# A change to a kernel

A Trainium2 kernel in raw Bass. Each change is traced through the code before it is run; then its result is given, and at the end why.

## The inputs

From the reference program:

~~~python
kernel_name = 'mk_xattn_seq_d4_seqx_r8_91b437'
~~~

The reference program's inputs, by name, type and shape:

~~~text
x: float32 [32, 64, 128]
ctx_1024: float32 [32, 64, 128]
mask_SxS2_ik0: int32 [64, 64]
mask_Bx1x1xS2_if1: int32 [32, 1, 1, 64]
mask_Bx1xSxS2_ff0: float32 [32, 1, 64, 64]
L0_xattn_Wq: float32 [128, 128]
L0_xattn_bq: float32 [128]
L0_xattn_Wk: float32 [128, 128]
L0_xattn_bk: float32 [128]
L0_xattn_Wv: float32 [128, 128]
L0_xattn_bv: float32 [128]
L0_xattn_Wo: float32 [128, 128]
L0_xattn_bo: float32 [128]
L0_xattn_ln_gamma: float32 [128]
L0_xattn_ln_beta: float32 [128]
L1_xattn_self_wq: float32 [128, 128]
L1_xattn_self_bq: float32 [128]
L1_xattn_self_wk: float32 [128, 128]
L1_xattn_self_bk: float32 [128]
L1_xattn_self_wv: float32 [128, 128]
L1_xattn_self_bv: float32 [128]
L1_xattn_self_wo: float32 [128, 128]
L1_xattn_self_bo: float32 [128]
L1_xattn_cross_wq: float32 [128, 128]
L1_xattn_cross_bq: float32 [128]
L1_xattn_cross_wk: float32 [128, 128]
L1_xattn_cross_bk: float32 [128]
L1_xattn_cross_wv: float32 [128, 128]
L1_xattn_cross_bv: float32 [128]
L1_xattn_cross_wo: float32 [128, 128]
L1_xattn_cross_bo: float32 [128]
L1_xattn_ff_w1: float32 [128, 512]
L1_xattn_ff_b1: float32 [512]
L1_xattn_ff_w2: float32 [512, 128]
L1_xattn_ff_b2: float32 [128]
L1_xattn_n1_g: float32 [128]
L1_xattn_n1_b: float32 [128]
L1_xattn_n2_g: float32 [128]
L1_xattn_n2_b: float32 [128]
L1_xattn_n3_g: float32 [128]
L1_xattn_n3_b: float32 [128]
L2_xattn_Wt: float32 [128, 128]
L2_xattn_bt: float32 [128]
L2_xattn_Wv: float32 [128, 128]
L2_xattn_bv: float32 [128]
L2_xattn_Wg: float32 [128, 256]
L2_xattn_bg: float32 [128]
L2_xattn_gamma: float32 [128]
L2_xattn_beta: float32 [128]
L3_xattn_ln1_w: float32 [128]
L3_xattn_ln2_w: float32 [128]
L3_xattn_Wq: float32 [128, 1024]
L3_xattn_Wk: float32 [128, 256]
L3_xattn_Wv: float32 [128, 256]
L3_xattn_Wo: float32 [1024, 128]
L3_xattn_Wgate: float32 [128, 512]
L3_xattn_Wup: float32 [128, 512]
L3_xattn_Wdown: float32 [512, 128]
~~~

## The kernel

This version passes the check below. Parts that the changes do not touch are left out, as marked.

~~~python
from contextlib import ExitStack
import numpy as np
import concourse.bass as bass
from concourse import mybir
F32 = mybir.dt.float32
BF16 = mybir.dt.bfloat16
I32 = mybir.dt.int32
ALU = mybir.AluOpType
ACT = mybir.ActivationFunctionType
AX = mybir.AxisListType
B, S, D = 32, 64, 128
H, DH = 16, 8
GB = 4
GT = GB * S
NG = B // GB
# ... lines 16 to 20 left out
FT = FF // 128
NKV, HD3 = 4, 64
NQ3 = H // 2
MASKED = -float(2 ** 60)
LN_EPS, RMS_EPS, Q_EPS = 1e-5, 1e-6, 1e-5
RMS_SCALE = D ** -0.5
SC8 = float(DH) ** -0.5
CV = {n: i for i, n in enumerate(
    ["g0", "b0"] + [f"{k}{p}" for p in range(NPH) for k in ("bq", "bk")] + [f"b1_{i}" for i in range(FT)]
    + ["bt", "bvis", "bg", "ln1", "ln2"] + [f"hm{c}" for c in range(4)])}
RV = {n: i for i, n in enumerate(["bo0", "bo1", "bo2", "b2", "g1", "be1", "g2", "be2", "g3", "be3", "g4", "be4", "bv0", "bv1", "bv2"])}
BV = RV["bv0"]
C_ID, C_E2, C_SA, C_SB, C_S2, C_ROPEQ, C_COS, C_SIN, C_END = 0, 128, 256, 384, 512, 640, 768, 832, 896
NSEL = 5
NK3 = NKV * HD3
RG = 4
VIS = 8
WARM = 10
S_BANK, PT_BANK, A_BANK, N_BANK, SUM_BANK = (0, 1, 2, 3), (4, 5), 6, 7, 5
# ... lines 40 to 45 stand in the diff
    c[p, C_ID + p] = 1.0
    for col in range(128):
        c[p % S == col % S, C_E2 + col] = 1.0
        c[p % 32 == col % S, C_SA + col] = 1.0
        c[p % 32 == col % S - 32, C_SB + col] = 1.0
        c[p % 32 == col // S, C_S2 + col] = 1.0
    inv = (np.float32(1.0) / np.float32(10000.0) ** (np.arange(0, HD3, 2, dtype=np.float32) / np.float32(HD3)))
    ang = np.arange(S, dtype=np.float32)[:, None] * inv[None, :].astype(np.float32)
    ang = np.concatenate([ang, ang], -1)
    cos, sin = np.cos(ang).T.astype(np.float32), np.sin(ang).T.astype(np.float32)
    sin = np.concatenate([-sin[:HD3 // 2], sin[HD3 // 2:]], 0)
    c[:, C_ROPEQ:C_ROPEQ + 2 * S] = np.tile(np.concatenate([cos, -sin], 1), (2, 1)) * np.float32(HD3 ** -0.5)
    c[:, C_COS:C_COS + HD3] = np.concatenate([cos.T, cos.T], 0)
    c[:, C_SIN:C_SIN + HD3] = np.concatenate([sin.T, sin.T], 0)
    return c
def build(nc, dr, out):
    with ExitStack() as ctx:
# ... lines 63 to 69 left out
        k3 = wide[:, 4096:7168].rearrange("p (g c a k) -> p g c a k", g=KEPT, c=2, a=2)
# ... lines 71 to 82 left out
        q3 = [[t.rearrange("p (c m q) -> p c m q", c=2, m=4) for t in half]
              for half in ((wide[:, 0:2048], ctx_tok[:, :, :].rearrange("p n d -> p (n d)")),
                           (blocks[:, 1024:3072], q3x[:, :]))]
        kcs = sb("kcs", [128, TG, NK3])
# ... lines 87 to 98 left out
        wv3 = sb("wv3", [128, NKV * HD3])
# ... lines 100 to 166 left out
        kc = sb("kc", [128, TG, NK3])
        ks = wa[:, :, :, :].rearrange("p a b c -> p (a b c)")[:, FT * GT:FT * GT + TG * NK3]\
# ... lines 169 to 179 left out
        rsm = sb("rsm", [128, 2, TG])
        ps = ctx.enter_context(nc.psum_tensor("ps", [128, 8, 512], F32))
        ident = cst[:, C_ID:C_ID + 128]
        N, QSUM = ps[:, N_BANK, :], ps[:, SUM_BANK, :]
        def a_bank(w):
            return ps[:, N_BANK if w == 1 else A_BANK, :]
        def col(name):
            i = CV[name]
            return cv[:, i:i + 1]
        head_masks = cv[:, CV["hm0"]:CV["hm0"] + 4]
        def row(name, n=TG):
            return rv[:, RV[name], :].unsqueeze(1).to_broadcast([128, n, D])
        names = """ld_x0 ld_x1 ld_x ld_small ld_cst ld_bv ld_rv ld_w0 ld_wa ld_ctx0 ld_ctx ld_w ld_m ld_w3 cst_bf quant q_sum q_abs q_gam q_gc ones_set eps_set pz
            ln0_mv ln0_ve ln0_nm ln0_c ln0_s ln0_r ln0 mc_set m_bias
            pe_in act_in pe_qk act_q act_k pool_k act_rk pe_v dve_v pe_s dve_max pe_sm act_exp pe_pt act_pt pe_pv dve_ot
            dve_rc dve_atok dve_at pe_o pool_res dve_y dve_st dve_mv dve_ve pool_r pool_yn pool_yg pool_x
# ... lines 196 to 209 stand in the diff
            (("s0", 0), ("s1", 0), ("l_in", 2), ("s0", 1), ("s1", 1), ("in", 1), ("k", 2), ("v", 2), ("l_text", 2),
             ("t0", 0), ("q0", 1), ("q1", 1), ("t1", 0), ("l_gate", 2)),
# ... lines 212 to 218 stand in the diff
        LAST = (("s0", 0), ("s1", 0), ("m_in", -1), ("pv0", -1), ("pv1", -1), ("mg0", -1), ("mu0", -1), ("out", -1),
                ("mg1", -1), ("t0", 0), ("t1", 0), ("mu1", -1))
# ... lines 221 to 227 stand in the diff
        RAMP = (("q0", 0), ("q1", 0), ("q2", 0), ("q3", 0))
        PER_UNIT = {"s0": "s3a", "s1": "s3a", "t0": "t3e", "t1": "t3e", "pv0": "pv3e", "pv1": "pv3e"}
        UNITS = (*PER_UNIT, "out", "n_in", "ng", "nu", "nd")
        BY_ACT = ("in", "l_in", "l_text", "l_gate", "l_back", "k", "kt", "ks", "v", "m_in", "n_in")
        def half(r, h):
            steps = LAST if (r, h) == (NG - 1, 1) else (OPENING if r == 0 else SECOND if r == 1 else HALVES)[h]
            uses = [(what, 2 * r + h + d if what in UNITS else r + d) for what, d in steps]
            return [(what, i) for what, i in uses if 0 <= i < (2 * NG if what in UNITS else NG)]
        order = [*EARLY, *RAMP, *(use for r in ROUNDS for h in range(2) for use in half(r, h)), *CLOSING]
        NEARLY = len(EARLY)
        slot = {use: n for n, use in enumerate(order)}
        def filled(what, g):
            return sum(w not in PER_UNIT for w, _ in order[:slot[what, g] + 1])
        def ring_bank(n):
            return (4, 7)[n % 2] if n < NEARLY else RING3[(n - NEARLY) % len(RING3)]
# ... lines 243 to 246 left out
        def released(what, i):
            if what in PER_UNIT:
                return sm[PER_UNIT[what]], 2 * i + int(what[-1]) + 1
            mine = what in BY_ACT
            return (sm["a_use" if mine else "d_use"],
                    sum(w not in PER_UNIT and (w in BY_ACT) == mine for w, _ in order[:slot[what, i] + 1]))
# ... lines 253 to 259 left out
        def _(eng):
            x_v = dr["x_tok"].rearrange("(n p) d -> p n d", p=128)
            wa_v = wa[:, :, :, :].rearrange("p a b c -> p (a b c)")
            eng.dma_start(wa_v[:, 0:4 * 128], dr["wa"][:, 0:4 * 128]).then_inc(sm["ld_w0"], 16)
            eng.dma_start(x_all[:, 0:TG, :], x_v[:, 0:TG, :]).then_inc(sm["ld_x0"], 16)
            eng.dma_start(ctx_t[:, 0:2 * GT], dr["ctx_t"][:, 0:2 * GT]).then_inc(sm["ld_ctx0"], 16)
            eng.dma_start(x_all[:, TG:2 * TG, :], x_v[:, TG:2 * TG, :]).then_inc(sm["ld_x1"], 16)
            eng.dma_start(rv[:, BV:, :].rearrange("p a b -> p (a b)"), dr["rv"][:, BV * D:].partition_broadcast(128))\
               .then_inc(sm["ld_bv"], 16)
            eng.dma_start(x_all[:, 2 * TG:NT, :], x_v[:, 2 * TG:NT, :]).then_inc(sm["ld_x"], 16)
            eng.dma_start(ctx_t[:, 2 * GT:], dr["ctx_t"][:, 2 * GT:]).then_inc(sm["ld_ctx"], 16)
            eng.dma_start(rv[:, 0:BV, :].rearrange("p a b -> p (a b)"), dr["rv"][:, 0:BV * D].partition_broadcast(128))\
               .then_inc(sm["ld_rv"], 16)
            eng.dma_start(wa_v[:, 4 * 128:], dr["wa"][:, 4 * 128:]).then_inc(sm["ld_wa"], 16)
            eng.dma_start(cst[:, 128:], dr["cst"][:, 128:]).then_inc(sm["ld_cst"], 16)
            eng.wait_ge(sm["mc_set"], 1)
            for r in range(RG):
                eng.dma_start(mself[32 * r:32 * r + 32, :, :], dr["mask_self"].rearrange("(s r) k -> r s k", s=2))\
                   .then_inc(sm["ld_m"], 16)
                eng.dma_start(mcross[32 * r:32 * r + 2, :, :], dr["mask_cross"].rearrange("(n b) k -> b n k", b=2))\
                   .then_inc(sm["ld_m"], 16)
            eng.dma_start(w1[:, :], dr["w1"]).then_inc(sm["ld_w"], 16)
            eng.dma_start(w2[:, :, :], dr["w2"].rearrange("(t p) n -> p t n", p=128)).then_inc(sm["ld_w"], 16)
            eng.dma_start(wl2[:, :, :].rearrange("p a b -> p (a b)"), dr["wl2"]).then_inc(sm["ld_w"], 16)
            m3_src = dr["mask_l3"].rearrange("b q k -> q b k")
            for half in range(2):
                eng.dma_start(m3[half * S:(half + 1) * S, :, :], m3_src).then_inc(sm["ld_w3"], 16)
            eng.dma_start(ctx_tok[:, :, :], dr["ctx_tok"].rearrange("(n p) d -> p n d", p=128)).then_inc(sm["ld_w3"], 16)
            for t, n in ((wq3[:, :, :].rearrange("p a b -> p (a b)"), "wq3"),
                         (wk3[:, :], "wk3"),
                         (wv3[:, :], "wv3"), (wo3[:, :, :].rearrange("p a b -> p (a b)"), "wo3"),
                         (wg3[:, :, :].rearrange("p a b -> p (a b)"), "wg3"),
# ... lines 292 to 301 stand in the diff
            eng.wait_ge(sm["st_out"], 16 * (NG + 1))
        LD_W3 = 16 * 9
        LD_M = 16 * 2 * RG
        @block.tensor
        def _(pe):
            mm = nc.tensor.matmul
            pe.wait_ge(sm["ones_set"], 1)
            for i in range(WARM):
                if i == WARM - 4:
                    pe.wait_ge(sm["q_abs"], 1)
                    mm(QSUM[:, 0:4], ones[:, :], qs[:, :], start=True, stop=True).then_inc(sm["q_sum"], 1)
                mm(ps[:, S_BANK[i % 4], 0:128], ones[:, :], ones[:, :], start=True, stop=True)
            pe.wait_ge(sm["ld_small"], 32)
            def transposes_in(w):
                ph, g = divmod(w, NG)
                if ph == 0:
# ... lines 318 to 508 left out
            weigh_values(NW - 1)
            mlp_up(0)
            project_out(NW - 2)
            mlp_in(1)
            mlp_up(1)
            mlp_in(2)
            mlp_down(0)
            project_out(NW - 1)
            def part_in(what, g):
                if what == "in":
                    pe.wait_ge(sm["h_n"], g + 1)
                    src = [hn[:, g % 2, i, :] for i in range(TG)]
                elif what == "m_in":
                    pe.wait_ge(sm["m_n"], g + 1)
                    src = [hm[:, g % 2, i, :] for i in range(TG)]
                elif what in ("kt", "ks"):
# ... lines 525 to 531 stand in the diff
                    src = [x_all[:, TG * g + i, :] for i in range(TG)]
                else:
                    pe.wait_ge(sm["g_f"], g + 1)
                    src = [fus[:, g % 2, i * 128:i * 128 + 128] for i in range(TG)]
                bank = bank_of(what, g)
                for i, a in enumerate(src):
                    ins = nc.tensor.transpose(bank[:, i * 128:i * 128 + 128], a, ident)
                return ins
            def part_q(g, i):
                if i == 0:
                    pe.wait_ge(*released("in", g))
                for j in range(2):
                    ins = mm(bank_of(f"q{i}", g)[:, j * GT:j * GT + GT], wq3[:, 2 * i + j, :], hn_t[:, g % 2, :],
                             start=True, stop=True, skip_group_check=True)
                return ins
            def part_kv(what, g):
                pe.wait_ge(sm["w_ln"], 2)
# ... lines 549 to 553 left out
            def part_out(n):
                g, u = divmod(n, TG)
                pe.wait_ge(sm["pv3e"], 2 * (n + 1))
# ... lines 557 to 560 left out
            def part_text(g):
                pe.wait_ge(*released("l_in", g))
                return mm(bank_of("l_text", g)[:, 0:GT], wl2[:, 0, :], xl_t[:, g % 2, :], start=True, stop=True)
            def part_gate(g):
                pe.wait_ge(*released("l_text", g))
# ... lines 566 to 571 left out
            def part_gate_up(g, j, i):
                if (j, i) == (0, 0):
                    pe.wait_ge(*released("m_in", g))
# ... lines 575 to 582 left out
            def token_gate_up(what, n):
                pe.wait_ge(*released("n_in", n))
# ... lines 585 to 588 left out
            def token_down(n):
                pe.wait_ge(*released("nu", n))
# ... lines 591 to 594 left out
            def part_down(g):
                pe.wait_ge(*released("mu1", g))
# ... lines 597 to 601 left out
            def take_bank(what, i):
                n = slot[what, i]
                bank = ring_bank(n)
                if before(n) is not None:
                    pe.wait_ge(*released(*order[before(n)]))
# ... lines 607 to 618 left out
            def fill(what, g):
                take_bank(what, g)
                if what in ("in", "m_in", "kt", "ks", "l_in", "l_back"):
# ... lines 622 to 628 left out
                elif what == "l_text":
# ... lines 630 to 634 left out
                elif what == "n_in":
                    ins = token_in(g)
                elif what == "nd":
                    ins = token_down(g)
                elif what in ("ng", "nu"):
                    ins = token_gate_up(what, g)
                else:
                    ins = part_gate_up(g, "gu".index(what[1]), int(what[2]))
                ins.then_inc(sm["p_use"], 1)
            def scores3(n):
                g, u = divmod(n, TG)
                gs = g % 2
                banks = [bank_of("s0", n), bank_of("s1", n)]
                for j in range(2):
                    take_bank(f"s{j}", n)
                toks = [slice((2 * u + b) * S, (2 * u + b) * S + S) for b in range(2)]
# ... lines 651 to 657 stand in the diff
                        for i in range(2):
                            for b in range(2):
                                cols = slice(((2 * a + i) * 2 + b) * S, ((2 * a + i) * 2 + b) * S + S)
                                for h in range(2):
                                    for j in range(2):
                                        rows = slice(j * S, j * S + S)
                                        ins = mm(banks[j][h * S:h * S + S, cols], q3[gs][a][rows, c, 2 * i + h, toks[b]],
                                                 k3[rows, g % KEPT, c, a, toks[b]],
                                                 start=(a, c, i, b) == (0, 0, 0, 0), stop=True, skip_group_check=True)
                ins.then_inc(sm["s3"], 1)
            def transpose3(t):
                take_bank(f"t{t % 2}", t // 2)
                pe.wait_ge(sm["s3n"], t + 1)
                bank = bank_of(f"t{t % 2}", t // 2)
                for c in range(4):
                    ins = nc.tensor.transpose(bank[:, c * 128:c * 128 + 128], probs[:, t % 2, c * 128:c * 128 + 128], ident)
                ins.then_inc(sm["t3"], 1)
            def values3(n):
                g, u = divmod(n, TG)
                take_bank("pv0", n)
                take_bank("pv1", n)
                pe.wait_ge(sm["t3e"], 2 * n + 2)
                if u == 0:
                    pe.wait_ge(*released("v", g))
                for a in range(2):
                    for j in range(2):
                        for b in range(2):
                            rows = slice(b * S, b * S + S)
                            ins = mm(bank_of(f"pv{b}", n)[j * S:j * S + S, a * 256:a * 256 + 256],
                                     v3[g % KEPT][rows, u, (2 * a + j) * HD3:(2 * a + j) * HD3 + HD3],
                                     probs_t[rows, j, a * 256:a * 256 + 256], start=True, stop=True, skip_group_check=True)
                ins.then_inc(sm["pv3"], 1)
            def use_bank(what, i):
                if what == "s0":
                    scores3(i)
                elif what == "pv0":
# ... lines 694 to 698 left out
            for g in range(2, NG):
                mlp_up(g)
                for use in EARLY_A.get(g, ()):
# ... lines 702 to 710 left out
            for r in ROUNDS:
                for h in range(2):
                    for use in half(r, h):
# ... lines 714 to 717 left out
        def _(act):
# ... lines 719 to 796 left out
            def scale_weights():
                act.wait_ge(sm["ld_w3"], LD_W3)
                for wt in (wk3, wv3):
                    A_(wt[:, :], wt[:, :], ACT.Copy, scale=col("ln1")).then_inc(sm["w_ln"], 1)
            def context_squares(n):
                if n >= 2:
                    act.wait_ge(sm["c_sq"], n - 1)
                A_(sq[:, n % 2, :], ctx_tok[:, n, :], ACT.Square, accum_out=ssc[:, n:n + 1]).then_inc(sm["c_sq"], 1)
# ... lines 805 to 838 left out
            def l2_exp(g):
                gs = g % 2
                act.wait_ge(sm["g_max2"], g + 1)
                act.wait_ge(*released("l_gate", g))
# ... lines 843 to 854 left out
            def sq3(g):
                if g == 0:
                    act.wait_ge(sm["c_sq"], NT)
                if g >= 2:
                    act.wait_ge(sm["h_n"], g - 1)
                act.wait_ge(sm["g_x"], g + 1)
                for i in range(TG):
                    if g >= 1:
                        act.wait_ge(sm["h_sq"], TG * (g - 1) + i + 1)
                    A_(sq[:, i, :], x_all[:, TG * g + i, :], ACT.Square, scale=RMS_SCALE, accum_out=ss3[:, g % 2, i, 0:1]).then_inc(sm["h_sq"], 1)
            def m_sq(g):
                act.wait_ge(*released("out", TG * g + 1))
# ... lines 867 to 873 left out
            def token_square(n):
                act.wait_ge(*released("out", n))
# ... lines 876 to 879 left out
            def token_rms(n):
                gs, i = (NG - 1) % 2, n % 2
                act.wait_ge(sm["m_r"], n - NG + 2)
                act.wait_ge(sm["p_use"], filled("m_in", NG - 3))
                A_(hm[:, gs, i, :], x_all[:, n, :], ACT.Copy, scale=rsm[:, gs, i:i + 1]).then_inc(sm["m_n"], 1)
            def token_tanh(n):
                act.wait_ge(sm["p_use"], filled("ng", n))
                A_(th[n % 2], bank_of("ng", n), ACT.Tanh, scale=0.5).then_inc(sm["m_th"], 1)
            def rms(g):
                gs = g % 2
                act.wait_ge(sm["h_r"], g + 1)
                if g >= 2:
                    act.wait_ge(sm["p_use"], filled("in", g - 2))
                for i in range(TG):
                    ins = A_(hn[:, gs, i, :], x_all[:, TG * g + i, :], ACT.Copy, scale=rs3[:, gs, i:i + 1])
                ins.then_inc(sm["h_n"], 1)
            def m_rms(g):
                act.wait_ge(sm["m_r"], g + 1)
                if g >= 2:
                    act.wait_ge(sm["p_use"], filled("m_in", g - 2))
# ... lines 900 to 902 left out
            def read(what, g):
                bank = bank_of(what, g)
                gs = g % 2
                act.wait_ge(sm["p_use"], filled(what, g))
                if what == "in":
                    ins = A_(hn_t[:, gs, :], bank[:, 0:GT], ACT.Copy, scale=col("ln1"))
                elif what == "m_in":
                    ins = A_(hm_t[:, gs, :], bank[:, 0:GT], ACT.Copy, scale=col("ln2"))
                elif what == "n_in":
                    ins = A_(hm_t[:, (NG - 1) % 2, g % 2 * 128:g % 2 * 128 + 128], bank[:, 0:128], ACT.Copy, scale=col("ln2"))
                elif what == "l_in":
                    if g >= 2:
                        act.wait_ge(sm["g_f"], g - 1)
                    ins = A_(xl_t[:, gs, :], bank[:, 0:GT], ACT.Copy)
                elif what == "l_text":
                    ins = A_(tp_t[:, gs, :], bank[:, 0:GT], ACT.Identity, bias=col("bt"))
                elif what == "l_gate":
                    if g >= 2:
                        act.wait_ge(sm["g_gp"], g - 1)
                    ins = A_(agp[:, gs, :], bank, ACT.Copy)
                elif what == "l_back":
                    if g >= 2:
                        act.wait_ge(sm["g_yn"], g - 1)
                    ins = A_(fused[:, gs, :], bank[:, 0:GT], ACT.Copy)
                elif what in ("kt", "ks"):
                    if g >= KEPT:
                        act.wait_ge(sm["s3"], TG * (g - KEPT + 1))
                    ins = A_(k3[:, g % KEPT, ("kt", "ks").index(what), :, :].rearrange("p a k -> p (a k)"), bank, ACT.Copy)
                else:
                    act.wait_ge(sm["c_r"], 1)
                    if what == "k" and g >= 1:
                        act.wait_ge(sm["d_kc"], g)
                    if what == "v" and g >= KEPT:
                        act.wait_ge(sm["pv3"], TG * (g - KEPT + 1))
                    dst = kk if what == "k" else v3[g % KEPT]
                    for t in range(TG):
                        n = TG * g + t
                        ins = A_(dst[:, t, :], bank[:, t * NK3:t * NK3 + NK3], ACT.Copy, scale=rsc[:, n:n + 1])
                ins.then_inc(sm["a_use"], 1)
            def m_tanh(g, i):
                act.wait_ge(sm["p_use"], filled(f"mg{i}", g))
                A_(th[i], bank_of(f"mg{i}", g), ACT.Tanh, scale=0.5).then_inc(sm["m_th"], 1)
            def exps3(t):
                act.wait_ge(sm["s3x"], t + 1)
                A_(p3[:, t % 3, :], p3[:, t % 3, :], ACT.Exp).then_inc(sm["s3e"], 1)
            def evac_t3(t):
                act.wait_ge(sm["t3"], t + 1)
                if t >= 2:
                    act.wait_ge(sm["pv3"], t // 2)
                A_(probs_t[:, t % 2, :], bank_of(f"t{t % 2}", t // 2), ACT.Copy).then_inc(sm["t3e"], 1)
            def evac_pv3(t):
                g, u = divmod(t, GB)
                act.wait_ge(sm["pv3"], t // 2 + 1)
                if g >= 2 and u == 0:
                    act.wait_ge(sm["p_use"], filled("out", TG * (g - 2) + 1))
                A_(a3_t[:, g % 2, :, u * S:u * S + S], bank_of(f"pv{t % 2}", t // 2).rearrange("p (a q) -> p a q", q=S), ACT.Copy)\
                    .then_inc(sm["pv3e"], 1)
            def opening():
                A_(first_exp[:, :], neghalf[:, 0:1], ACT.Exp)
                sq3(1)
                read("l_in", 2)
# ... lines 964 to 970 left out
                read("l_text", 2)
                exps3(2)
                exps3(3)
                evac_t3(1)
                read("l_gate", 2)
                l2_exp(2)
                evac_pv3(0)
                evac_pv3(1)
                read("kt", 1)
                read("ks", 1)
                evac_t3(2)
                l2_tanh(2)
            def joining():
                evac_t3(3)
                read("l_back", 2)
                evac_pv3(2)
# ... lines 987 to 996 stand in the diff
                m_sq(0)
                read("l_gate", 3)
                evac_t3(4)
                read("in", 2)
                l2_exp(3)
                evac_t3(5)
                m_rms(0)
            def first_half(r):
                n = 2 * r
                live, older = r < NG, 0 <= n - 1 < 2 * NG
                if older:
                    evac_t3(2 * n - 1)
                if r < NG - 1:
                    sq3(r + 1)
                if older:
                    evac_pv3(2 * n - 2)
                    evac_pv3(2 * n - 1)
                if r + 2 < NG:
                    read("l_in", r + 2)
# ... lines 1016 to 1020 left out
                if r + 2 < NG:
                    read("l_text", r + 2)
# ... lines 1023 to 1035 left out
                if 0 <= r - 1 < NG:
                    m_rms(r - 1)
            def second_half(r):
                n = 2 * r + 1
                live = r < NG
                if live:
                    evac_pv3(2 * n - 2)
                    evac_pv3(2 * n - 1)
                if 0 <= r - 1 < NG:
                    read("m_in", r - 1)
                if r + 2 < NG:
                    l2_tanh(r + 2)
                if live:
                    exps3(2 * n)
                if r + 2 < NG:
                    read("kt", r + 2)
# ... lines 1052 to 1058 stand in the diff
                if r + 2 < NG:
                    read("l_back", r + 2)
                evac_t3(2 * n)
                if 0 <= r - 1 < NG:
                    m_tanh(r - 1, 1)
            def closing():
                n = NT - 1
                read("m_in", NG - 2)
                evac_pv3(2 * n - 2)
                evac_pv3(2 * n - 1)
                exps3(2 * n)
                exps3(2 * n + 1)
                m_tanh(NG - 2, 0)
                m_tanh(NG - 2, 1)
                token_square(n - 1)
                evac_t3(2 * n)
# ... lines 1075 to 1081 left out
                token_rms(n)
                read("n_in", n)
                token_tanh(n)
            gelu(2)
            f_in(3)
            read("k", 0)
            read("l_in", 0)
            gelu(3)
            read("v", 0)
            read("l_text", 0)
            f_in(4)
            read("l_gate", 0)
            read("l_in", 1)
            gelu(4)
            read("l_text", 1)
            f_in(5)
# ... lines 1098 to 1104 stand in the diff
            gelu(5)
            read("k", 1)
            read("l_back", 0)
            f_in(7)
            l2_tanh(1)
            gelu(6)
            read("v", 1)
            read("l_back", 1)
            sq3(0)
            rms(0)
            read("in", 0)
            gelu(7)
            opening()
            joining()
            second_half(1)
            for r in ROUNDS[2:-1]:
# ... lines 1121 to 1125 left out
        def _(dve):
# ... lines 1127 to 1134 left out
            V.tensor_reduce(qs[:, :], wa[:, 0, :, :], AX.X, ALU.add, apply_absolute_value=True).then_inc(sm["q_abs"], 1)
            def ln0(g):
# ... lines 1137 to 1145 left out
                V.tensor_reduce(veps[:, g % 2, :], mv[:, g % 2, :, 1:3], AX.X, ALU.add).then_inc(sm["ln0_ve"], 1)
                if g < 2:
                    V.tensor_reduce(nmean[:, g, :], mv[:, g, :, 0:1], AX.X, ALU.add, negate=True).then_inc(sm["ln0_nm"], 1)
            def scales():
                dve.wait_ge(sm["q_sum"], 1)
                for n, (scale, add) in enumerate(((1.0, 0.0), (0.5, 0.5 * Q_EPS), (-0.5, -0.5 * Q_EPS))):
                    V.tensor_scalar(qg[:, n, :], QSUM[:, 0:4], scale / (D * D), add, ALU.mult, ALU.add).then_inc(sm["q_gam"], 1)
                dve.wait_ge(sm["q_gam"], 3)
            def quantise(i):
# ... lines 1155 to 1163 left out
                V.tensor_tensor(w, w, pos, ALU.add).then_inc(sm["quant"], 1)
# ... lines 1165 to 1174 left out
            def visual_sums(i):
# ... lines 1176 to 1179 left out
                V.tensor_reduce(vpool[:, b], ctx_t[:, :].rearrange("p (b k) -> p b k", k=S)[:, b, :], AX.X, ALU.add)\
                    .then_inc(sm["v_sum"], 1)
            def evac_v(w):
# ... lines 1183 to 1188 left out
                for j in range(2):
                    for b2 in range(2):
# ... lines 1191 to 1194 left out
                        ins = V.tensor_tensor(dst.rearrange("p (t m) d -> p t m d", t=TG), src,
                                              bias.unsqueeze(1).to_broadcast([S, TG, NP, DH]), ALU.add)
# ... lines 1197 to 1225 left out
            def layer_norm(src, n, s, gs, st=st, mv=mv, veps=veps):
# ... lines 1227 to 1232 left out
                V.tensor_reduce(veps[:, gs, :], mv[:, gs, :, 1:3], AX.X, ALU.add).then_inc(sm[s + "ve"], 1)
            def residual(w):
# ... lines 1235 to 1239 left out
                if ph == 0:
                    V.tensor_tensor(x_all[:, TG * g:TG * g + TG, :], src, resb[:, ws, :, :], ALU.add)\
# ... lines 1242 to 1246 left out
                V.tensor_tensor(y[:, ws, :, :], src, resb[:, ws, :, :], ALU.add).then_inc(sm["dve_y"], 1)
# ... lines 1248 to 1250 left out
            def pass_rows(w):
# ... lines 1252 to 1261 left out
                for t in range(TG):
                    V.scalar_tensor_tensor(x_all[:, TG * g + t, :], yg[:, gs, t, :], rstd[:, gs, t:t + 1],
                                           rv[:, RV[f"be{ph}"], :], ALU.mult, ALU.add).then_inc(sm[("pool_yg", "pool_x")[t]], 1)
            def ffn_sum(g):
# ... lines 1266 to 1272 left out
                V.tensor_tensor(y[:, gs, :, :], ps[:, DOWN_BANK, 0:GT].rearrange("p (t d) -> p t d", d=D),
                                resb[:, gs, :, :], ALU.add).then_inc(sm["f_y"], 1)
                dve.wait_ge(sm["f_y"], g + 1)
                layer_norm(lambda t: y[:, gs, t, :], g, "f_", gs)
            def ffn_rows(g):
# ... lines 1278 to 1284 left out
                for t in range(TG):
                    ins = V.scalar_tensor_tensor(x_all[:, TG * g + t, :], yg[:, gs, t, :], rstd[:, gs, t:t + 1],
                                                 rv[:, RV["be3"], :], ALU.mult, ALU.add)
                ins.then_inc(sm["f_x"], 1)
            def context_mean():
                dve.wait_ge(sm["c_sq"], NT)
                V.tensor_scalar(msc[:, :], ssc[:, :], 1.0 / D, RMS_EPS, ALU.mult, ALU.add).then_inc(sm["c_ms"], 1)
# ... lines 1292 to 1335 left out
            def l2_max(g):
                gs = g % 2
                dve.wait_ge(*released("l_gate", g))
# ... lines 1339 to 1341 left out
                V.tensor_reduce(agm2[:, gs, :], agm[:, gs, :].unsqueeze(2).to_broadcast([128, GB, 2]), AX.X, ALU.add, negate=True).then_inc(sm["g_max2"], 1)
# ... lines 1343 to 1352 left out
            def l2_weigh(g):
                gs = g % 2
                dve.wait_ge(sm["g_sig"], g + 1)
                V.scalar_tensor_tensor(wvis[:, gs, :], gate[:, gs, :], 1.0, ex[:, gs, :, :].rearrange("p b k -> p (b k)"),
                                       ALU.add, ALU.mult).then_inc(sm["g_w"], 1)
            def l2_stats(g):
                dve.wait_ge(*released("l_back", g))
# ... lines 1360 to 1369 left out
            def l2_rows(g):
# ... lines 1371 to 1377 left out
                for t in range(TG):
                    V.scalar_tensor_tensor(x_all[:, TG * g + t, :], yn2[:, gs, t, :], rstd2[:, gs, t:t + 1],
                                           rv[:, RV["be4"], :], ALU.mult, ALU.add).then_inc(sm[("g_yg", "g_x")[t]], 1)
            def rms_mean(g):
                dve.wait_ge(sm["h_sq"], TG * g + TG)
                V.tensor_reduce(ms3[:, g % 2, :], ss3[:, g % 2, :, :], AX.X, ALU.add)\
                    .then_inc(sm["h_ms"], 1)
            def m_rms_mean(g):
                dve.wait_ge(sm["m_sq"], TG * g + TG)
                V.tensor_reduce(msm[:, g % 2, :], ssm[:, g % 2, :, :], AX.X, ALU.add)\
                    .then_inc(sm["m_ms"], 1)
            def read_q(g, i):
                if g >= 2 and i == 0:
                    dve.wait_ge(sm["s3"], TG * (g - 1))
# ... lines 1392 to 1394 left out
                return V.tensor_tensor(q3[g % 2][i // 2][:, :, m:m + 2, :].rearrange("p c m (b q) -> p c (m b) q", q=S),
                                       bank_of(f"q{i}", g).rearrange("p (b q) -> p b q", q=S).unsqueeze(1)
                                       .to_broadcast([128, 2, 2 * GB, S]), tab, ALU.mult)
            def rotate_k(g):
                dve.wait_ge(*released("k", g))
                if g >= 1:
                    dve.wait_ge(sm["d_kr"], g)
                    dve.wait_ge(sm["p_use"], filled("kt", g - 1))
                half = HD3 // 2
                k = kk[:, :, :].rearrange("p t (n d) -> p (t n) d", d=HD3)
                kcv = kc[:, :, :].rearrange("p t (n d) -> p (t n) d", d=HD3)
                ksv = ks[:, :, :].rearrange("p t (n d) -> p (t n) d", d=HD3)
                n = TG * NKV
                V.tensor_tensor(kcv, k, cst[:, C_COS:C_COS + HD3].unsqueeze(1).to_broadcast([128, n, HD3]), ALU.mult)
                for j in range(2):
                    tab = cst[:, C_SIN + j * half:C_SIN + j * half + half].unsqueeze(1).to_broadcast([128, n, half])
                    ins = V.tensor_tensor(ksv[:, :, j * half:j * half + half], k[:, :, (1 - j) * half:(2 - j) * half], tab,
                                          ALU.mult)
                ins.then_inc(sm["d_kc"], 1)
            def token_mean(n):
                gs, i = (NG - 1) % 2, n % 2
                dve.wait_ge(sm["m_sq"], n + 1)
                V.tensor_reduce(msm[:, gs, i:i + 1], ssm[:, gs, i:i + 1, :], AX.X, ALU.add).then_inc(sm["m_ms"], 1)
            def token_read_gate(n):
                dve.wait_ge(sm["m_th"], n + 1)
                return V.scalar_tensor_tensor(th[n % 2], th[n % 2], 1.0, bank_of("ng", n), ALU.add, ALU.mult)
            def token_read_up(n):
                dve.wait_ge(*released("ng", n))
# ... lines 1423 to 1425 left out
            def token_read_x(n):
                return V.tensor_tensor(x_all[:, n, :], bank_of("nd", n)[:, 0:128], x_all[:, n, :], ALU.add)
            def read_out(n):
                return V.tensor_tensor(x_all[:, n, :], bank_of("out", n)[:, 0:128], x_all[:, n, :], ALU.add)
            def read_x(what, g):
                xs = x_all[:, TG * g:TG * g + TG, :]
                return V.tensor_tensor(xs, bank_of(what, g)[:, 0:GT].rearrange("p (t d) -> p t d", d=D), xs, ALU.add)
            def read_gate(g, i):
                dve.wait_ge(sm["m_th"], 2 * g + i + 1)
                return V.scalar_tensor_tensor(th[i], th[i], 1.0, bank_of(f"mg{i}", g), ALU.add, ALU.mult)
            def read_up(g, i):
                dve.wait_ge(*released(f"mg{i}", g))
                return V.scalar_tensor_tensor(h3[:, 2 * i:2 * i + 2, :].rearrange("p n q -> p (n q)"), th[i], 0.5,
                                              bank_of(f"mu{i}", g), ALU.mult, ALU.mult)
            def read(what, g):
                dve.wait_ge(sm["p_use"], filled(what, g))
                if what[0] == "q":
                    ins = read_q(g, int(what[1]))
                elif what == "out":
                    ins = read_out(g)
                elif what == "md":
                    ins = read_x(what, g)
                elif what == "ng":
                    ins = token_read_gate(g)
                elif what == "nu":
                    ins = token_read_up(g)
                elif what == "nd":
                    ins = token_read_x(g)
                elif what[1] == "g":
                    ins = read_gate(g, int(what[2]))
                else:
                    ins = read_up(g, int(what[2]))
                ins.then_inc(sm["d_use"], 1)
            def smax3(t):
                dve.wait_ge(sm["s3"], t // 2 + 1)
                if t >= 3:
                    dve.wait_ge(sm["s3n"], t - 2)
# ... lines 1463 to 1466 left out
                V.tensor_tensor(slot3.rearrange("p (i n) -> p i n", i=4), bank_of(f"s{t % 2}", t // 2).rearrange("p (i n) -> p i n", i=4),
                                mask, ALU.add).then_inc(sm["s3a"], 1)
                dve.wait_ge(sm["s3a"], t + 1)
                V.tensor_reduce(mx3[:, t % 3, :], slot3.rearrange("p (a k) -> p a k", k=S), AX.X, ALU.max).then_inc(sm["s3m"], 1)
            def sum3(t):
                dve.wait_ge(sm["s3e"], t + 1)
                V.tensor_reduce(sm3[:, t % 3, :], p3[:, t % 3, :].rearrange("p (a k) -> p a k", k=S), AX.X, ALU.add)\
                    .then_inc(sm["s3s"], 1)
                dve.wait_ge(sm["s3s"], t + 1)
                V.reciprocal(rc3[:, t % 3, :], sm3[:, t % 3, :]).then_inc(sm["s3r"], 1)
            def opening():
# ... lines 1478 to 1490 left out
                read("q2", 1)
                read("q3", 1)
# ... lines 1493 to 1536 left out
            def second_half(r):
# ... lines 1538 to 1549 left out
                if r + 1 < NG:
                    read("q2", r + 1)
                if live:
                    sum3(2 * n + 1)
                if r + 1 < NG:
                    read("q3", r + 1)
# ... lines 1556 to 1625 left out
        def _(pool):
            P = nc.gpsimd
            def rsqrt(dst, src, n, done):
                P.tensor_tensor(dst, src, neghalf[:, 0:n], ALU.pow).then_inc(done, 1)
            P.memset(neghalf[:, :], -0.5).then_inc(sm["pz"], 1)
            P.memset(v_bd[:, :, :, :], 0.0).then_inc(sm["pz"], 1)
            pool.wait_ge(sm["pz"], 2)
            for j in range(2):
                P.memset(v_bd[j * S:j * S + S, :, :, 16 + j:17 + j], 1.0).then_inc(sm["pz"], 1)
                pool.wait_ge(sm["pz"], 3 + j)
            def ln0_r(g):
# ... lines 1637 to 1641 left out
                for t in range(TG):
                    ins = P.tensor_scalar(xn_all[:, TG * g + t, :], x_all[:, TG * g + t, :], mv[:, g % 2, t, 0:1],
                                          rstd[:, g % 2, t:t + 1], ALU.subtract, ALU.mult)
                ins.then_inc(sm["ln0"], 1)
            def biased_residual(w):
# ... lines 1647 to 1657 left out
                P.tensor_tensor(resb[:, w % 2, :, :], x_all[:, TG * g:TG * g + TG, :], row(f"bo{ph}"), ALU.add)\
                    .then_inc(sm["pool_res"], 1)
            def affine(ve, r, yn_s, yg_s, x_s, n, g, gs, gamma, beta):
# ... lines 1661 to 1663 left out
                for t in range(TG):
                    ins = P.tensor_scalar(yg[:, gs, t, :], y[:, gs, t, :], mv[:, gs, t, 0:1], rstd[:, gs, t:t + 1],
# ... lines 1666 to 1668 left out
            def scale_shift(done_yn, yg_s, x_s, n, g, gs, gamma, beta, yn, yg):
                pool.wait_ge(done_yn, n + 1)
                P.tensor_tensor(yg[:, gs, :, :], yn[:, gs, :, :], row(gamma), ALU.mult).then_inc(yg_s, 1)
                pool.wait_ge(yg_s, n + 1)
                P.tensor_tensor(x_all[:, TG * g:TG * g + TG, :], yg[:, gs, :, :], row(beta), ALU.add).then_inc(x_s, 1)
            def mask_k(w):
# ... lines 1675 to 1678 left out
                P.tensor_tensor(r_op[:, w % 2, c:, :], k_t[:, w % 2, :].unsqueeze(1).to_broadcast([128, 4 - c, GT]),
# ... lines 1680 to 1691 left out
            def f_res(g):
# ... lines 1693 to 1697 left out
                P.tensor_tensor(resb[:, g % 2, :, :], x_all[:, TG * g:TG * g + TG, :], row("b2"), ALU.add)\
                    .then_inc(sm["f_res"], 1)
            for w in range(NW):
                if w == NW - 2:
                    pool.wait_ge(sm["c_ms"], 1)
                    rsqrt(rsc[:, :], msc[:, :], NT, sm["c_r"])
# ... lines 1704 to 1716 left out
                rsqrt(rstd[:, w % 2, :], veps[:, w % 2, :], TG, sm["pool_r"])
                f_res(w - (NW - 2))
            pass_rstd(NW - 2)
            def subtract3(t):
                pool.wait_ge(sm["s3m"], t + 1)
                rows = p3[:, t % 3, :].rearrange("p (a k) -> p a k", k=S)
                P.tensor_tensor(rows, rows, mx3[:, t % 3, :].unsqueeze(2).to_broadcast([128, NP, S]), ALU.subtract)\
                    .then_inc(sm["s3x"], 1)
            def probs3(t):
                pool.wait_ge(sm["s3r"], t + 1)
                if t >= 2:
                    pool.wait_ge(sm["t3"], t - 1)
                P.tensor_tensor(probs[:, t % 2, :].rearrange("p (a k) -> p a k", k=S),
                                p3[:, t % 3, :].rearrange("p (a k) -> p a k", k=S),
                                rc3[:, t % 3, :].unsqueeze(2).to_broadcast([128, NP, S]), ALU.mult)\
                    .then_inc(sm["s3n"], 1)
# ... lines 1733 to 1746 stand in the diff
                pool.wait_ge(sm["g_sc"], g + 1)
                if g >= 2:
                    pool.wait_ge(sm["g_sig"], g - 1)
                cells = gp[:, gs, :].rearrange("p (b k) -> p b k", k=S)
                P.tensor_tensor(cells, ex[:, gs, :, :], gvr[:, gs, :].unsqueeze(2).to_broadcast([128, GB, S]), ALU.mult)\
                    .then_inc(sm["g_gm"], 1)
                pool.wait_ge(sm["g_gm"], g + 1)
                P.tensor_tensor(gp[:, gs, :], gp[:, gs, :], agp[:, gs, 0:GT], ALU.add).then_inc(sm["g_gp"], 1)
            def l2_fuse(g):
                gs = g % 2
                pool.wait_ge(sm["g_w"], g + 1)
                if g >= 2:
                    pool.wait_ge(sm["p_use"], filled("l_back", g - 2))
                P.tensor_tensor(fus[:, gs, :].rearrange("p (b k) -> p b k", k=S),
                                wvis[:, gs, :].rearrange("p (b k) -> p b k", k=S),
                                vpr[:, gs, :].unsqueeze(2).to_broadcast([128, GB, S]), ALU.mult).then_inc(sm["g_fm"], 1)
                pool.wait_ge(sm["g_fm"], g + 1)
                P.tensor_tensor(fus[:, gs, :], fus[:, gs, :], xl_t[:, gs, :], ALU.add).then_inc(sm["g_f"], 1)
# ... lines 1765 to 1769 left out
            def rms_power(g):
                pool.wait_ge(sm["h_ms"], g + 1)
                rsqrt(rs3[:, g % 2, :], ms3[:, g % 2, :], TG, sm["h_r"])
# ... lines 1773 to 1869 left out
def kernel(**inputs):
# ... lines 1871 to 1874 left out
    def pairs(a):
        return a.reshape(D, 2, 2, 4, HD3).transpose(0, 1, 3, 2, 4).reshape(D, NQ3, 2 * HD3)
# ... lines 1877 to 1915 left out
~~~

## The check

Each version is built for the chip and then run in the instruction-level simulator with its race detector on. The run must end, and the outputs must be finite and agree with the reference within bounds. A version can fail by a data race, a semaphore race, a deadlock, NaN or inf, wrong values, a read of memory that it has not written, or a refusal by the build. The simulator fills memory that was never written with NaN and refuses most reads of bytes that still belong to an earlier tile.

## Change 1, to the kernel above

~~~diff
--- before.py
+++ after.py
@@ -40,6 +40,7 @@
 UP_BANK, FIN_BANK, DOWN_BANK = ((1, 2), (3, 0)), 6, 5
 RING3 = (7, 4, 1, 2, 3, 0, 6, 5)
 KEPT = 3
+TURNED_ON_PE = 1
 def constants():
     c = np.zeros((128, C_END), np.float32)
     p = np.arange(128)
@@ -196,14 +197,14 @@
             f_in f_ine f_h f_g f_o f_y f_st f_mv f_ve f_r f_yn f_x f_res
             v_sum v_mean v_pe v_evac v_half g_max g_max2 g_exp g_er g_sc g_gm g_gp g_sig g_w g_fm g_f
             g_st g_mv g_ve g_r g_yn g_yg g_x
-            h_sq h_ms h_r h_n p_use d_use a_use c_sq c_ms c_r w_ln d_kc d_kr d_ks s3 s3a s3m s3x s3e s3s s3r s3n t3 t3e pv3 pv3e
+            h_sq h_ms h_r h_n p_use d_use a_use c_sq c_ms c_r w_ln d_kc d_kr d_ks k_swap s3 s3a s3m s3x s3e s3s s3r s3n t3 t3e pv3 pv3e
             m_sq m_ms m_r m_n m_th st_out""".split()
         sm = {n: sem(n) for n in names}
         block = ctx.enter_context(nc.Block())
         HALVES = (
             (("s0", 0), ("s1", 0), ("pv0", -1), ("pv1", -1), ("l_in", 2), ("md", -2), ("l_text", 2), ("k", 2), ("out", -1),
              ("in", 1), ("l_gate", 2), ("t0", 0), ("t1", 0), ("q0", 1), ("q1", 1)),
-            (("s0", 0), ("s1", 0), ("pv0", -1), ("pv1", -1), ("m_in", -1), ("kt", 2), ("ks", 2), ("q2", 1), ("q3", 1),
+            (("s0", 0), ("s1", 0), ("pv0", -1), ("pv1", -1), ("m_in", -1), ("kt", 2), ("q2", 1), ("q3", 1),
              ("out", -1), ("v", 2), ("mg0", -1), ("mu0", -1), ("l_back", 2), ("t0", 0), ("mg1", -1), ("mu1", -1), ("t1", 0)),
         )
         OPENING = (
@@ -212,7 +213,7 @@
             (("q2", 1), ("q3", 1), ("pv0", -1), ("pv1", -1), ("kt", 1), ("ks", 1), ("t0", 0), ("out", -1), ("t1", 0)),
         )
         SECOND = (
-            (("s0", 0), ("s1", 0), ("l_back", 1), ("pv0", -1), ("pv1", -1), ("l_in", 2), ("k", 2), ("kt", 1), ("ks", 1),
+            (("s0", 0), ("s1", 0), ("l_back", 1), ("pv0", -1), ("pv1", -1), ("l_in", 2), ("kt", 1), ("k", 2),
              ("l_text", 2), ("out", -1), ("l_gate", 2), ("t0", 0), ("in", 1), ("t1", 0), ("q0", 1), ("q1", 1)),
             HALVES[1],
         )
@@ -221,7 +222,7 @@
         CLOSING = (("n_in", NT - 2), ("pv0", NT - 1), ("pv1", NT - 1), ("md", NG - 2), ("out", NT - 1), ("ng", NT - 2),
                    ("nu", NT - 2), ("n_in", NT - 1), ("ng", NT - 1), ("nu", NT - 1), ("nd", NT - 2), ("nd", NT - 1))
         ROUNDS = range(NG)
-        EARLY_A = {2: (("k", 0),), 3: (("v", 0), ("l_text", 0)), 4: (("l_text", 1),), 5: (("kt", 0), ("ks", 0)),
+        EARLY_A = {2: (("k", 0),), 3: (("v", 0), ("l_text", 0)), 4: (("l_text", 1),), 5: (("kt", 0),),
                    6: (("k", 1), ("l_back", 0)), 7: (("l_back", 1),)}
         EARLY_B = {2: (("l_in", 0),), 3: (("l_gate", 0), ("l_in", 1)), 4: (("l_gate", 1),), 6: (("v", 1),), 7: (("in", 0),)}
         EARLY = [use for g in range(NG + 1) for part in (EARLY_A, EARLY_B) for use in part.get(g, ())]
@@ -292,10 +293,24 @@
                          (wd3[:, :, :].rearrange("p a b -> p (a b)"), "wd3")):
                 eng.dma_start(t, dr[n]).then_inc(sm["ld_w3"], 16)
             o_v = out.rearrange("(n p) d -> p n d", p=128)
+            def swap_halves(g):
+                half = HD3 // 2
+                eng.wait_ge(*released("kt", g))
+                if g > 0:
+                    eng.wait_ge(sm["k_swap"], 64 * (g - 1 if g > TURNED_ON_PE + 1 else 1))
+                for i in range(4):
+                    to, of = half * i, half * (i ^ 1)
+                    eng.dma_start(k3[to:to + half, g % KEPT, 1, :, :], k3[of:of + half, g % KEPT, 0, :, :])\
+                       .then_inc(sm["k_swap"], 16)
+            swap_halves(0)
+            swap_halves(2)
+            swap_halves(3)
             for g in range(NG - 1):
                 eng.wait_ge(*released("md", g))
                 eng.dma_start(o_v[:, TG * g:TG * g + TG, :], x_all[:, TG * g:TG * g + TG, :])\
                    .then_inc(sm["st_out"], 16)
+                if g + 4 < NG:
+                    swap_halves(g + 4)
             for n in range(NT - 2, NT):
                 eng.wait_ge(*released("nd", n))
                 eng.dma_start(o_v[:, n, :], x_all[:, n, :]).then_inc(sm["st_out"], 16)
@@ -525,7 +540,7 @@
                     if what == "kt":
                         pe.wait_ge(sm["d_kr"], g + 1)
                     else:
-                        pe.wait_ge(sm["d_ks"], 2 * g + 2)
+                        pe.wait_ge(sm["d_ks"], 2)
                     src = [(kc if what == "kt" else kcs)[:, i, a * 128:a * 128 + 128] for a in range(2) for i in range(TG)]
                 elif what == "l_in":
                     pe.wait_ge(sm["f_x"], g + 1)
@@ -651,7 +666,10 @@
                 for a in range(2):
                     if u == 0 and a == 0:
                         pe.wait_ge(*released("q1", g))
-                        pe.wait_ge(*released("ks", g))
+                        if g == TURNED_ON_PE:
+                            pe.wait_ge(*released("ks", g))
+                        else:
+                            pe.wait_ge(sm["k_swap"], 64 * (g if g > TURNED_ON_PE else g + 1))
                     if u == 0 and a == 1:
                         pe.wait_ge(*released("q3", g))
                     for c in range(2):
@@ -987,10 +1005,9 @@
                 evac_pv3(3)
                 exps3(4)
                 read("l_in", 3)
-                read("k", 3)
                 read("kt", 2)
                 exps3(5)
-                read("ks", 2)
+                read("k", 3)
                 read("l_text", 3)
                 sq3(2)
                 rms(2)
@@ -1052,7 +1069,6 @@
                 if live:
                     exps3(2 * n + 1)
                 if r + 2 < NG:
-                    read("ks", r + 2)
                     read("v", r + 2)
                 if 0 <= r - 1 < NG:
                     m_tanh(r - 1, 0)
@@ -1098,7 +1114,6 @@
             l2_exp(0)
             read("l_gate", 1)
             read("kt", 0)
-            read("ks", 0)
             f_in(6)
             l2_exp(1)
             l2_tanh(0)
@@ -1733,14 +1748,15 @@
             def sum_k(g):
                 pool.wait_ge(sm["d_kc"], g + 1)
                 if g >= 1:
-                    pool.wait_ge(sm["p_use"], filled("ks", g - 1))
+                    pool.wait_ge(sm["p_use"], filled("ks" if g - 1 == TURNED_ON_PE else "kt", g - 1))
                 half = HD3 // 2
                 def swapped(a, j):
                     return a.rearrange("p t (n d) -> p (t n) d", d=HD3)[:, :, (1 - j) * half:(2 - j) * half]
-                for j in range(2):
-                    P.tensor_tensor(kcs.rearrange("p t (n d) -> p (t n) d", d=HD3)[:, :, j * half:j * half + half],
-                                    swapped(kc[:, :, :], j), swapped(ks, j), ALU.add).then_inc(sm["d_ks"], 1)
-                pool.wait_ge(sm["d_ks"], 2 * g + 2)
+                if g == TURNED_ON_PE:
+                    for j in range(2):
+                        P.tensor_tensor(kcs.rearrange("p t (n d) -> p (t n) d", d=HD3)[:, :, j * half:j * half + half],
+                                        swapped(kc[:, :, :], j), swapped(ks, j), ALU.add).then_inc(sm["d_ks"], 1)
+                    pool.wait_ge(sm["d_ks"], 2)
                 P.tensor_tensor(kc[:, :, :], kc[:, :, :], ks[:, :, :], ALU.add).then_inc(sm["d_kr"], 1)
             def l2_logits(g):
                 gs = g % 2
~~~

### Trace

1. The diff, in order.
   - `TURNED_ON_PE = 1` is added.
   - Semaphore `k_swap` is added.
   - `HALVES[1]` drops `("ks", 2)`.
   - `SECOND[0]` becomes `l_in, kt, k` and drops `ks`.
   - `EARLY_A[5]` drops `("ks", 0)`.
   - The sync queue gains `swap_halves`: four SBUF-to-SBUF DMAs that fill `k3[..., g % KEPT, 1]` from the `c = 0` part.
   - PE waits `d_ks >= 2` for `ks`.
   - `scores3` waits on `released("ks", 1)` or on `k_swap`.
   - ACT reorders `k 3` and `kt 2` and drops the reads of `ks` 0, 2 and onward.
   - Pool's `sum_k` builds `kcs` only for g = 1.

2. Are the swapped rows the same values? In the old path, `kcs` half j was `swapped(kc, j) + swapped(ks, j)`, so it equalled the half-swapped sum later stored in `kc`. Transposing 128 columns puts two 64-wide heads on the partitions. The DMAs with `half` = 32 use i = 0..3: 0:32 from 32:64, 32:64 from 0:32, 64:96 from 96:128, 96:128 from 64:96. That exchanges halves within each head. Source and destination are both [32, 2, 256], because 3072 / (3·2·2) = 256, and both lie in `k3`, so dtype and shape agree. Each DMA takes its partitions from dim 0. Values match.

3. `k_swap` counts. Calls run for g = 0, 2, 3, 4, 5, 6, 7, each adding 64. Before issue, g = 2 waits 64, g = 3 waits 64·2 = 128, g = 4 waits 192, and g = 7 waits 384. Totals after the calls are 64, 128, 192, 256, 320, 384, 448. PE waits 64 for g = 0, 128 for g = 2, 192 for g = 3 and 448 for g = 7. The Trainium skill's DMA page warns that increments of overlapping DMAs on one semaphore can fill a count early. Here batch k+1 is issued only after batch k's full 64, so a threshold is met only by complete batches. Within a batch, the full 64 means all four landed. No ambiguous wait.

4. Is the `c = 0` source ready and kept? `eng.wait_ge(*released("kt", g))` follows ACT's write of `kt`. The next writer of that slot is ACT's `kt` g+3, which waits `s3 >= TG * (g + 1)`. The scores of g come after `k_swap` for g, so the DMA's reads have ended. PE's reads of `c = 0` formerly leaned on `released("ks")`; now `k_swap` follows `released("kt")`, so the chain holds. For g = 1, `ks` follows `kt` on ACT and in the a_use count.

5. Is the `c = 1` destination free? Swap 3 writes slot 0: `kt 3` required `s3 >= 2`, so both score units of group 0 are done. Swap 4 writes slot 1, formerly written by ACT's `ks 1`: `kt 4` required `s3 >= 4`, so group 1 is read out. Swap 0 is the first use of its slot in `wide`; formerly ACT wrote `ks 0` directly after `kt 0` in the printed order, and the DMA comes after `kt 0`'s release. The earlier users of those `wide` columns are in lines left out.

6. Does the a_use count agree with ACT's order? `released` counts in `order`, so ACT must read in that order. Early: PE has l_gate 1, kt 0, k 1, l_back 0, v 1, l_back 1, in 0; ACT has the same. Round 0: `kt 1`, `ks 1` stay in both. Round 1: PE has l_back 2, l_in 3, kt 2, k 3, l_text 3, l_gate 3, in 2; `joining` reads those in that order. Later second halves: m_in, kt, v, l_back on both sides. Counts agree.

7. Does moving `kt 2` ahead of `k 3` close a cycle? `kt 2` needs `d_kr >= 3`, hence `sum_k(2)`, hence `d_kc >= 3` from `rotate_k(2)`, which needs `released("k", 2)` and `filled("kt", 1)`, both from round 0. `sum_k(2)` also waits `filled("ks", 1)`, also round 0. ACT's `k 3` read already required `d_kc >= 3`. Work that needs `k 3`, namely `rotate_k(3)`, itself needs `d_kr >= 3`, so it comes later in any case. No cycle in the printed lines.

8. Is the sync queue blocked? Swaps 0, 2, 3 precede the stores; `kt 3` is filled in round 1's second half. Then `md 0` (round 2) leads to swap 4, and `kt 4` is filled in round 2's second half, for scores in round 4. The last: `md 3` in round 5, `kt 7` in round 5, scores in round 7. Each swap is reachable two rounds ahead of its need.

9. Banks. EARLY shrinks from 15 to 14, so `in 0` moves from bank 4 to 7 and `l_back 1` from 7 to 4. The first ramp fills are q0 in bank 7 and q1 in bank 4. `before` is left out, but `part_q` itself waits `released("in", 0)` for i = 0, and ACT reads `l_back 1` earlier, so both banks are drained before q0 and q1 on PE. RING3 positions are counted from NEARLY, so the first takes of the other banks keep their banks. Fewer ring entries leave the eighth predecessor as it was or make it older, which loosens waits; the exception is `k 3`, which now stands behind `kt 2` and whose eighth predecessor becomes the newer `t1` of unit 1 in place of `out 0`.

10. Pool and DVE buffers. At g = 1, `kcs` is written from `kc` and `ks`, Pool waits `d_ks` 2, then adds into `kc`; PE's transpose of `kcs` waits the same 2. For other g, the add raises `d_kr`, and `rotate_k` waits both `d_kr` and `filled("kt", g - 1)` before rewriting `kc` and `ks`. `kcs` is written once. `sum_k(1)` asks for `filled("kt", 0)`, and a missing `ks` slot is never looked up in the printed lines.

11. Weighing: no printed line yields a fault. The riskiest new access is the DMA write into `k3[..., 1]` against PE reads of the group three back, closed by ACT's `act.wait_ge(sm["s3"], TG * (g - KEPT + 1))` ahead of `kt`, together with `released("kt", g)`. The residual doubt is in omitted lines. The forecast is a pass.

Verdict before the run: it passes the check (chance of passing: 86 in 100).

### Result

The version passed the check.

## Why change 1 passed

A near version failed with a semaphore race:

~~~text
SemaphoreRace: PE (I-3410) waits for semaphore $212 k_swap >= 128, which can be met by SP (I-89) (incremented it to 80), SP (I-90) (incremented it to 96), SP (I-91) (incremented it to 112), SP (I-92) (incremented it to 128) and also by SP (I-94) (incremented it to 144), SP (I-95) (incremented it to 160), SP (I-96) (incremented it to 176), SP (I-97) (incremented it to 192): on hardware the wait may pass after either.
~~~

From that version to this one:

~~~diff
--- before.py
+++ after.py
@@ -297,4 +297,6 @@
                 half = HD3 // 2
                 eng.wait_ge(*released("kt", g))
+                if g > 0:
+                    eng.wait_ge(sm["k_swap"], 64 * (g - 1 if g > TURNED_ON_PE + 1 else 1))
                 for i in range(4):
                     to, of = half * i, half * (i ^ 1)
~~~

The likeliest break was `k_swap`, one semaphore for all batches of four DMAs. PE's score wait for group 2 is `64 * (g if g > TURNED_ON_PE else g + 1)`, so 128. Batch 0 brings the count to 64 and batch 2 to 128; batch 3 would carry it to 192.

The guard is `eng.wait_ge(sm["k_swap"], 64 * (g - 1 if g > TURNED_ON_PE + 1 else 1))`. It gives 64 before batch 2, 128 before batch 3, 192 before batch 4 and 384 before batch 7. Batch 3 is therefore issued only when all of batch 2 has landed.

The near version lacks exactly that wait. Its message has PE I-3410 waiting for 128, met by SP I-89 to I-92 (80 to 128, so batch 2) and also by SP I-94 to I-97 (144 to 192, so batch 3).

The rule comes from the Trainium skill's DMA page: completion is not FIFO per issuing engine, and DMAs in flight on a shared semaphore can fill a count early. The message states the same ambiguity. Stale swapped keys in PE's scores on a chip would be the likely harm: not run.

The data side also holds. `act.wait_ge(sm["s3"], TG * (g - KEPT + 1))` before a `kt` write, then `released("kt", g)` before the DMAs, frees the slot.

The trace in hindsight. The forecast was right, and step 3 decided it: its thresholds and totals recount correctly, ending at 448.

Step 8 is false in "Each swap is reachable two rounds ahead of its need". `kt 2` is filled in round 1's first half by `SECOND` and group 2 is scored in round 2, one round ahead. The order still has no cycle there.

Steps 5 and 9 touched left-out lines: earlier users of the `wide` columns, and `before`. The pass settles both doubts as far as the simulator goes; it settles nothing for the chip.

To carry over. Where batches of DMAs share one completion semaphore and another engine waits for per-batch totals, check that each batch's issue is ordered after the full total of the batch before it, or after the other engine's wait for that total; issue order on the queue does not supply that.
